# A change to a kernel

A Trainium2 kernel in raw Bass. Each change is traced through the code before it is run; then its result is given, and at the end why.

## The inputs

From the reference program:

~~~python
kernel_name = 'mk_recurrent_d1_jaxref_r8_3ea9d3'
~~~

The reference program's inputs, by name, type and shape:

~~~text
L0_attn_x: float32 [4, 512, 128]
L0_attn_Wq: float32 [8, 128, 128]
L0_attn_Wk: float32 [8, 128, 128]
L0_attn_Wv: float32 [8, 128, 128]
L0_ffn_ln_g: float32 [128]
L0_ffn_ln_b: float32 [128]
L0_ffn_w_qkv: float32 [3072, 128]
L0_ffn_w_lo: float32 [128, 1024]
L0_ffn_rt_q: float32 [2, 128]
L0_ffn_rt_kv: float32 [2, 128]
L0_ffn_qnorm_g: float32 [2, 128]
L0_ffn_cnorm_g: float32 [2, 128]
L0_ffn_null_kv: float32 [2, 2, 16, 1, 64]
L0_ffn_w_q: float32 [2, 1024, 128]
L0_ffn_w_kv: float32 [2, 2048, 128]
L0_ffn_w_out: float32 [2, 128, 1024]
~~~

## The kernel

This version passes the check below. Parts that the changes do not touch are left out, as marked.

~~~python
from contextlib import ExitStack
import numpy as np
import concourse.bass as bass
from concourse import mybir
P = 128
B, N, D = 4, 512, 128
BLK = N // P
NB = B * BLK
HA = 8
DH = 64
H = 16
PAIRS = H // 2
W = 64
NW = N // W
ON_ACT = (3, 4)
WQ = NW - 1
G = 2
NQ, NKV = 32, 128
NITER = 20
CTX = N - W
KV_W0 = 2
KV_ROWS = (WQ - KV_W0) * B * G
Q_ROWS = WQ * B * G
Q_AT = 64
NEG = -1.0e30
TAKEN = -3.0e38
EPS = [max(4.0 * 0.7**i, 0.03) for i in range(NITER + 1)]
LOWEST = -87.33655
SCALE = DH**-0.5
UNITS = 4
F32 = mybir.dt.float32
BF16 = mybir.dt.bfloat16
ALU = mybir.AluOpType
ACT = mybir.ActivationFunctionType
AX = mybir.AxisListType
def kv_row(w, g, b):
    return (w - KV_W0) * G * B + g * B + b
def q_row(w, g, b):
    return w * G * B + g * B + b
def shape_constants():
# ... lines 41 to 43 left out
    i = np.arange(P)
    c["causal"] = ((i[:, None] <= i[None, :]) / f(N)).astype(f)
    inv = (f(1.0) / np.power(f(10000.0), np.arange(0, DH, 2, dtype=f) / f(DH))).astype(f)
    ang = (np.arange(N, dtype=f)[:, None] * inv[None, :]).astype(f)
    cos, sin = np.cos(ang).astype(f), np.sin(ang).astype(f)
    by_block = lambda t: t.reshape(BLK, P, -1).transpose(1, 0, 2).copy()
    c["cos"] = by_block(np.concatenate([cos, cos], 1))
    c["sin"] = by_block(np.concatenate([-sin, sin], 1))
    q, k = np.arange(P)[:, None] % W, np.arange(P)[None, :]
    first = np.where(k <= q, 0.0, NEG)
    later = np.where((k >= q) & (k - W <= q), 0.0, NEG)
# ... lines 55 to 71 left out
    c["eps"] = np.tile(np.stack([1.0 / e, e]).astype(f)[None], (P, 1, 1))
    c["iota"] = np.tile(np.arange(1, P + 1, dtype=f), (P, 1))
    h4, qq = np.arange(P) // NQ, np.arange(P) % NQ
    c["own"] = (h4[:, None] == np.arange(H)[None, :] % 4).astype(f)
    c["fold"] = (qq[:, None] == np.arange(NQ)[None, :]).astype(f)
    return c
CONSTS = ["ident", "causal", "cos", "sin", "window", "rmask", "rinvk", "half", "eps", "iota", "own", "fold"]
def build(nc, dram, out):
    ctx = ExitStack()
    with ctx:
        def sb(name, shape, dt=F32):
            return ctx.enter_context(nc.sbuf_tensor(name, shape, dt))
        def sem(name):
            return ctx.enter_context(nc.semaphore(name))
# ... lines 86 to 114 left out
        NK = sb("NK", [P, G, H])
        NV = sb("NV", [H, G, D])
        wscr = sb("wscr", [P, 2, D])
        gscr = sb("gscr", [P, D])
        RS = sb("RS", [P, CTX])
        RU = sb("RU", [P, CTX])
        RE = sb("RE", [P, CTX])
# ... lines 122 to 132 left out
        rcount = sb("rcount", [P, BLK, G * B])
        rcnt = sb("rcnt", [P, BLK, B])
        EARLY = 14080
        early = sb("early", [P, EARLY])
        STAGE = 14720
        stage = sb("stage", [P, STAGE])
        def part(region, at, shape):
            size = int(np.prod(shape))
            names = "abcd"[:len(shape)]
            v = region[:, at:at + size]
            if len(shape) == 1:
                return v, at + size
            spec = f"p ({' '.join(names)}) -> p {' '.join(names)}"
            return v.rearrange(spec, **{n: s for n, s in zip(names, shape)}), at + size
# ... lines 147 to 216 left out
        oN, o = part(stage, o, [2, BLK, D])
        sN, o = part(stage, o, [2, BLK, D])
        assert o <= routed_weights, o
        o = routed_weights
# ... lines 221 to 223 left out
        qrep, o = part(stage, o, [WQ, 4, NQ])
        yN, o = part(stage, o, [2, BLK, D])
        eN, o = part(stage, o, [2, BLK, D])
        res, o = part(stage, o, [NB, D])
        assert o <= STAGE, o
# ... lines 229 to 237 left out
        ps = ctx.enter_context(nc.psum_tensor("ps", [P, 8, N], F32))
# ... lines 239 to 326 left out
        y_ready = sem("y_ready")
        sy_ready = sem("sy_ready")
        e_ready = sem("e_ready")
        res_in = sem("res_in")
        s_out = sem("s_out")
        N_CONST = len(CONSTS) - 1 + 7
        def at_least(eng, s, n):
            if not isinstance(n, int) or n > 0:
                eng.wait_ge(s, n)
        def sweep(eng, n, body):
            body(0, True, False)
            with eng.Fori(1, n - 1) as i:
                body(i, False, False)
            body(n - 1, False, True)
        def sequences(eng, body):
            body(0, 0, 0, None)
            for g in range(G):
                if g > 0:
                    body(g, 0, g * B, (g - 1, B - 1, g * B - 1))
                with eng.Fori(1, B) as b:
                    body(g, b, b + g * B, (g, b - 1, b + (g * B - 1)))
        LAST = (G - 1, B - 1, G * B - 1)
        A_STEPS = [[(m, m * P, m * P, (m + 1) * P) for m in range(BLK)],
# ... lines 350 to 353 left out
        STEP_HEADS = NITER // UNITS
# ... lines 355 to 385 left out
        def _(pool):
# ... lines 387 to 419 left out
            def head(h):
                at_least(pool, y_out, 4 * h)
                pool.tensor_copy(gscr[:], GA[:, h, :]).then_inc(g_loaded, 1)
# ... lines 423 to 430 left out
            pool.wait_ge(w_in, W_W2C + 8)
            def add(p, b, ahead):
                u = 4 * p + b + ahead
                k = (b + ahead) % 2
                pool.wait_ge(roped, u + 1)
                at_least(pool, qkT_out, u - 1)
                pool.tensor_tensor(rot[:, k].rearrange("p a b -> p (a b)"),
                                   r1[:, k].rearrange("p a b c -> p (a b c)"),
                                   r2[:, k].rearrange("p a b c -> p (a b c)"), ALU.add).then_inc(rot_in, 1)
            def w2_load(p):
                if not isinstance(p, int) or p > 0:
                    pool.wait_ge(out_out, 4 * p)
                pool.tensor_copy(wscr[:], W2B[:, bass.ts(p, 2), :]).then_inc(w2_loaded, 1)
            def pick_columns(b):
                if b == 0:
                    pool.wait_ge(qcode_in, 1)
                for j in range(BLK):
                    for g in range(G):
                        r = g * B + b
                        t = pool.tensor_scalar(OHQ[:, b * BLK + j, g * W:(g + 1) * W], iota[:, 0:W],
                                               qcode[:, j, r:r + 1], None, ALU.is_equal)
                t.then_inc(ohq_in, 1)
            add(0, 0, 0)
            add(0, 0, 1)
            def pair(p, first, last):
                for b in range(UNITS):
                    if not (last and b >= 2):
                        add(p, b, 2)
                    if b == 0:
                        w2_load(p)
                    if first:
                        pick_columns(b)
            sweep(pool, PAIRS, pair)
            pool.wait_ge(qsel_in, B)
            def onehots(g, b, it, k):
# ... lines 466 to 469 left out
                for c in range((k + 3) // 2):
# ... lines 471 to 473 left out
                    t = pool.tensor_scalar(OH[0:rows, k % 2, c, :], iota[0:rows, :], kvcol[0:rows, k % 2, c:c + 1],
                                           None, ALU.is_equal)
                t.then_inc(oh_in, 1)
                if rows < P:
# ... lines 478 to 492 left out
            for b in range(B):
                pool.wait_ge(y_ready, b + 1)
                pool.wait_ge(ft_in, 3 * b + 3)
                pool.tensor_tensor(sN[:, b % 2].rearrange("p j n -> p (j n)"),
                                   sN[:, b % 2].rearrange("p j n -> p (j n)"),
                                   yN[:, b % 2].rearrange("p j n -> p (j n)"), ALU.mult).then_inc(sy_ready, 1)
        @block.tensor
        def _(pe):
            def bank(i, n=1):
                return ps[:, i] if n == 1 else ps[:, i:i + n]
            def job(k):
                at_least(pe, prep_in, k - 3)
                return bank(4 + k % 4)
            def product(to, j, lhs, rhs):
                for k in range(4):
                    h = 8 * (j // 2) + 2 * k + j % 2
                    rows = slice(DH * (h % 2), DH * (h % 2 + 1))
                    t = pe.matmul(to[:, k * D:(k + 1) * D], lhs[rows, h // 2, :], rhs[rows, h // 2, :],
                                  start=True, stop=True)
                return t
# ... lines 513 to 561 left out
            def a_y(h, b, jobs=0):
                u = 4 * h + b
                pe.wait_ge(g_loaded, h + 1)
                at_least(pe, v_in, u)
                if jobs:
                    pe.wait_ge(w_in, jobs)
                pe.matmul(bank(7), gscr[:], xnT[:, b, :], start=True, stop=True).then_inc(y_out, 1)
            def a_v(h, b):
                u = 4 * h + b
                pe.wait_ge(y_in, u + 1)
                for k in range(BLK):
                    t = pe.matmul(ps[:, 7, k * D:(k + 1) * D], xnT[:, b, k * P:(k + 1) * P],
                                  wvT[:, bass.ds(h, 1), :].rearrange("p o d -> p (o d)"), start=True, stop=True)
                t.then_inc(v_out, 1)
            def a_scores(h, b, s):
                u = 4 * h + b
                if s == 0:
                    pe.wait_ge(y_in, u + 1)
                if s == 0:
                    at_least(pe, diag_in, u)
                else:
                    at_least(pe, relu_in, 2 * u + s - 2)
                for m, at, q0, q1 in A_STEPS[s]:
                    t = pe.matmul(ps[:, 4 + s, at:at + q1 - q0], xnT[:, b, m * P:(m + 1) * P],
                                  yT[:, b % 2, q0:q1], start=True, stop=True)
                t.then_inc(sc_out, 1)
            def a_sums(h, b, s):
                u = 4 * h + b
                if s == 0:
                    pe.wait_ge(v_in, u + 1)
                    pe.wait_ge(diag_in, u + 1)
                else:
                    pe.wait_ge(relu_in, 2 * u + s)
                for m, at, q0, q1 in A_STEPS[s]:
                    t = pe.matmul(ps[:, b, q0:q1], vN[:, b % 2, m, :], simA[:, b % 2, s, at:at + q1 - q0],
                                  start=False, stop=False, skip_group_check=True)
                return t
# ... lines 599 to 617 left out
            def close(b):
                pe.matmul(bank(b), identb[:], zerob[:], start=False, stop=True).then_inc(pv_done, 1)
            def b_project(p, b, ahead):
                u = 4 * p + b + ahead
                at_least(pe, roped, u)
                q, c = (p, b + ahead) if b + ahead < UNITS else (p + 1, b + ahead - UNITS)
                to = ps[:, 0:2].rearrange("p k (a n) -> p (k a) n", a=2)
                for k in range(BLK):
                    t = pe.matmul(to[:, k, :], xlnT[:, c, k * P:(k + 1) * P],
                                  wqk[:, bass.ds(q, 1), :].rearrange("p o n -> p (o n)"), start=True, stop=True)
                t.then_inc(qk_out, 1)
# ... lines 629 to 676 left out
            def b_turn(p, b, ahead):
                u = 4 * p + b + ahead
                k = (b + ahead) % 2
                pe.wait_ge(rot_in, u + 1)
                at_least(pe, pT_in, u - 1)
                for i in range(2):
                    for t4 in range(BLK):
                        t = pe.transpose(ps[:, 2 + i, t4 * P:(t4 + 1) * P], rot[:, k, t4, i * P:(i + 1) * P],
                                         ident[:])
                t.then_inc(qkT_out, 1)
# ... lines 687 to 699 left out
            def b_turn_probs(p, b, ahead_turned):
                u = 4 * p + b
                for w in range(NW):
                    if w % 4 == 0:
                        pe.wait_ge(norm_in, 2 * u + 1 + w // 4)
                        if ahead_turned and w == 0:
                            pe.wait_ge(qT_in, 2 * u + 4)
                        elif ahead_turned:
                            pe.wait_ge(kT_in, u + 2)
                    t = pe.transpose(ps[:, 2 + w // 4, (w % 4) * P:(w % 4 + 1) * P], pB[:, b % 2, w, :], ident[:])
                t.then_inc(pT_out, 1)
            def b_mix(p, b, i):
                u = 4 * p + b
                pe.wait_ge(pT_in, u + 1)
                at_least(pe, ax_in, 2 * u + i)
                for k in range(4):
                    w = 4 * i + k
                    t = pe.matmul(ps[:, 6, k * P:(k + 1) * P], xln[:, b * 7 + max(w - 1, 0), :],
                                  pTB[:, b % 2, w, :], start=True, stop=True)
                t.then_inc(ax_out, 1)
            def b_out(p, b, i):
                u = 4 * p + b
                if i == 0:
                    pe.wait_ge(w2_loaded, p + 1)
                    at_least(pe, loc_in, u)
                pe.wait_ge(ax_in, 2 * u + i + 1)
                for hf in range(2):
                    t = pe.matmul(ps[:, 7, i * N // 2:(i + 1) * N // 2].rearrange("p (w q) -> p w q", q=W),
                                  wscr[:, hf, :], axB[:, b % 2, 4 * i:4 * i + 4, hf * W:(hf + 1) * W],
                                  start=(hf == 0), stop=(hf == 1))
                if i == 1:
                    t.then_inc(out_out, 1)
            def pick_queries(b):
                pe.wait_ge(ohq_in, b + 1)
                if b < 2:
                    pe.wait_ge(roped, UNITS * PAIRS)
                else:
                    pe.wait_ge(qsel_in, b - 1)
                for j in range(BLK):
                    t = pe.matmul(ps[:, b % 2, j * P:(j + 1) * P], xhat[:, b * BLK + j, :],
                                  OHQ[:, b * BLK + j, :], start=True, stop=True)
                t.then_inc(qsel_out, 1)
# ... lines 742 to 745 left out
            def pair(p, first, last):
                for b in range(UNITS):
                    before = (p, b - 1) if b > 0 else (None if first else (p - 1, UNITS - 1))
                    b_scores(p, b)
                    turned = not (last and b == UNITS - 1)
                    if not (last and b >= 2):
                        b_project(p, b, 2)
                    if before:
                        b_mix(*before, 0)
                    if last and b >= 2:
                        pick_queries(2 * b - 4)
                        pick_queries(2 * b - 3)
                    if turned:
                        b_turn(p, b, 1)
                    if before:
                        b_mix(*before, 1)
                        b_out(*before, 0)
                        b_out(*before, 1)
                    if turned:
                        b_turn_probs(p, b, turned)
# ... lines 766 to 768 left out
            def gather(b, it, k):
                at_least(pe, xt_in, it * 6 + k)
                if k > 0:
                    at_least(pe, oh_in, it * 5 + k)
                n = 1 if k == 0 else (k + 3) // 2
                for c in range(n):
                    rows = P if k == 0 else min(P, W * (k + 2) - c * P)
                    onehot = ident[:] if k == 0 else OH[0:rows, k % 2, c, :]
                    t = pe.matmul(ps[:, 4, 0:D], onehot,
                                  xhat[0:rows, bass.ds(b * BLK + c, 1), :].rearrange("p o d -> p (o d)"),
                                  start=(c == 0), stop=(c == n - 1))
                t.then_inc(gx_out, 1)
            def turn(it, k):
                at_least(pe, xn_in, it * 6 + k + 1)
                pe.transpose(ps[:, 4, P:2 * P], XN[:, k, :], ident[:]).then_inc(xt_out, 1)
            def expand(g, b, it, s):
                if s > 1:
                    at_least(pe, (u_act, u_dve)[s % 2], it * 4 + s // 2)
                elif s == 0:
                    at_least(pe, cout_in, it - 1)
                for i in range(2):
                    t = pe.matmul(ps[:, s % 2, i * WQ * NQ:(i + 1) * WQ * NQ], G2[:, g * H + 2 * s + i, :],
                                  qsel[:, g, bass.ds(b, 1), NQ:].rearrange("p o n -> p (o n)"),
                                  start=True, stop=True)
                t.then_inc(u_out, 1)
            def nulls(g, it):
                at_least(pe, rep_in, it + 1)
                pe.wait_ge(u_dve, it * 4 + 4)
                for w in range(WQ):
                    t = pe.matmul(ps[:, 1, w * H:(w + 1) * H], qrep[:, w].rearrange("p r q -> p (r q)"),
                                  NK[:, g, :], start=True, stop=True)
                t.then_inc(null_out, 1)
# ... lines 801 to 814 left out
            def turn_probs(it, w):
                pe.wait_ge(cnorm_in, it * WQ + w + 1)
                at_least(pe, cpT_in, it * WQ + w)
                for hg in range(4):
                    t = pe.transpose(ps[:, 3, hg * P:(hg + 1) * P], pC[:, w % 3, hg, :], ident[:])
                t.then_inc(cpT_out, 1)
            def mix(it, w):
                n = W if w == 0 else P
                pe.wait_ge(cpT_in, it * WQ + w + 1)
                at_least(pe, cax_in, it * WQ + w)
                pe.matmul(ps[:, 2, :], XN[0:n, max(w - 1, 0), :], pTC[0:n, w % 2, :],
                          start=True, stop=True).then_inc(cax_out, 1)
            def null_probs(it):
                pe.wait_ge(pn16_in, it + 1)
                for w in range(WQ):
                    t = pe.matmul(ps[0:H, 1, 256 + w * NQ:256 + (w + 1) * NQ],
                                  pn16[:, 4 * w:4 * w + 4, :].rearrange("p a b -> p (a b)"), fold[:],
                                  start=True, stop=True)
                t.then_inc(pnT_out, 1)
            def project(g, it, part):
                if part == 0:
                    pe.wait_ge(cax_in, it * WQ + WQ)
                for h in range(part * H // 2, (part + 1) * H // 2):
                    pe.matmul(ps[:, 0, 0:WQ * NQ], W2C[:, g * H + h, :],
                              axC[:, h].rearrange("p w q -> p (w q)"), start=(h == 0), stop=False)
                if part == 1:
                    pe.wait_ge(pnT_in, it + 1)
                    pe.matmul(ps[:, 0, 0:WQ * NQ], NV[:, g, :], pnT[:], start=False, stop=True).then_inc(cout_out, 1)
# ... lines 843 to 919 left out
            def spread(b):
                pe.wait_ge(ft_in, 3 * b + 3)
                at_least(pe, y_ready, b)
                for j in range(BLK):
                    to = slice(j * P, (j + 1) * P)
                    pe.matmul(ps[:, 5, to], OHS[:, b % 2, j, :], oN[:, b % 2, j, :], start=True, stop=False)
                    t = pe.matmul(ps[:, 5, to], loc[:, b, to], ident[:], start=False, stop=True)
                t.then_inc(fin_out, 1)
            g, _, it = LAST
            turn_probs(it, 5)
            turn_back(0)
            mix(it, 4)
            turn_probs(it, 6)
            spread(0)
            mix(it, 5)
            null_probs(it)
            turn_back(1)
            mix(it, 6)
            spread(1)
            turn_back(2)
            project(g, it, 0)
            spread(2)
            turn_back(3, late=False)
            project(g, it, 1)
            pe.wait_ge(cout_in, G * B)
            turn_back(3, early=False)
            spread(3)
        @block.scalar
        def _(act):
            act.preload_act_table_set("natural_log_exp_and_others")
            act.wait_ge(s_var, 1)
            act.activation(tmp3[:, 0, :], var3[:, 0, :], ACT.Ln)
            act.drain()
            act.activation(rs3[:, 0, :], tmp3[:, 0, :], ACT.Exp, scale=-0.5).then_inc(s_ln, 1)
            def job(k):
                act.wait_ge(prep_out, k + 1)
                return ps[:, 4 + k % 4, :]
            def evacuate(j0, n, to):
                for j in range(n):
                    act.activation(to[:, 4 * j:4 * j + 4, :], job(j0 + j).rearrange("p (a b) -> p a b", b=D),
                                   ACT.Copy).then_inc(prep_in, 1)
            def by_half(to, j):
                at = 8 * (j // 2) + j % 2
                return to[:, at:at + 7:2, :]
            def evacuate_w2b(j0, j1):
                for j in range(j0, j1):
                    act.activation(by_half(W2B, j), job(J_W2B + j).rearrange("p (a b) -> p a b", b=D),
                                   ACT.Copy).then_inc(prep_in, 1)
            evacuate(J_GA, 2, GA)
            evacuate_w2b(0, 2)
            act.wait_ge(s_var, 2)
            act.activation(tmp3[:, 1:3, :], var3[:, 1:3, :], ACT.Ln)
            act.drain()
            act.activation(rs3[:, 1:3, :], tmp3[:, 1:3, :], ACT.Exp, scale=-0.5).then_inc(s_ln, 1)
            evacuate_w2b(2, 4)
            act.wait_ge(s_const, 16 * N_CONST)
            for b in range(B):
                act.activation(xnT[:, b, :], job(J_XNT + b), ACT.Copy).then_inc(prep_in, 1)
            for b in range(B):
                act.activation(xlnT[:, b, :], job(J_XLNT + b), ACT.Identity, bias=lnb[:, 0:1],
                               scale=lng[:, 0:1]).then_inc(prep_in, 1)
            evacuate(J_XLN, 7, xln)
            act.activation(cgs[:], cg[:], ACT.Copy, scale=SCALE)
            act.wait_ge(r_start, 1)
            def descend(i, first=False):
                if not first:
                    act.wait_ge(r_u, i)
                act.activation(RE[:], rmask[:] if first else RU[:], ACT.Exp, scale=eps[:, 0, bass.ds(i, 1)],
                               accum_out=rsum[:])
                act.drain()
                act.activation(rln[:], rsum[:], ACT.Ln, scale=rinvk[:, 0:1]).then_inc(r_l, 1)
            def a_y(h, b):
                act.wait_ge(y_out, 4 * h + b + 1)
                act.activation(yT[:, b % 2, :], ps[:, 7, :], ACT.Copy).then_inc(y_in, 1)
            def a_relu(h, b, s):
                act.wait_ge(sc_out, 3 * (4 * h + b) + s + 1)
                n = (N, 2 * P)[s - 1]
                act.activation(simA[:, b % 2, s, 0:n], ps[:, 4 + s, 0:n], ACT.Relu,
                               scale=1.0 / N).then_inc(relu_in, 1)
            def weights(job):
                act.wait_ge(w_out, job + 1)
                blocks = ps[:, 7, :].rearrange("p (a b) -> p a b", b=D)
                if job == W_NULL:
                    for g in range(G):
                        act.activation(NK[:, g, :], ps[:, 7, g * H:(g + 1) * H], ACT.Copy, scale=qg[:, g:g + 1])
                    t = act.activation(NV[:], ps[0:H, 7, P:P * (1 + G)].rearrange("p (g d) -> p g d", g=G), ACT.Copy)
                else:
                    to, gain, j = (G2, qg, job) if job < W_NULL else (W2C, cg, job - W_W2C)
                    g = j * G // 8
                    t = act.activation(by_half(to, j), blocks, ACT.Copy, scale=gain[:, g:g + 1])
                t.then_inc(w_in, 1)
            a_y(0, 0)
            def head(h, first=False, last=False, steps=False, jobs=None):
                for b in range(UNITS):
                    if not (last and b == UNITS - 1):
                        a_y(*((h, b + 1) if b < UNITS - 1 else (h + 1, 0)))
                    end = last and b == UNITS - 1
                    if end:
                        weights(jobs + 2 * b)
                    a_relu(h, b, 1)
                    if jobs is not None:
                        weights(jobs + 2 * b + end)
                    a_relu(h, b, 2)
                    if steps:
                        descend(4 * h + b, first=(first and b == 0))
                    if jobs is not None and not end:
                        weights(jobs + 2 * b + 1)
                if jobs == 0:
                    weights(W_NULL)
            head(0, first=True, steps=True, jobs=0)
            with act.Fori(1, STEP_HEADS) as h:
                head(h, steps=True)
            with act.Fori(STEP_HEADS, HA - 1) as h:
                head(h)
            head(HA - 1, last=True, jobs=W_W2C)
            def b_turned(p, b, ahead):
                u = 4 * p + b + ahead
                act.wait_ge(qkT_out, u + 1)
                at_least(act, sim_out, 2 * u)
                q = ps[:, 2, :].rearrange("p (w q) -> p w q", q=W)
                for hf in range(2):
                    rows = slice(DH * hf, DH * (hf + 1))
                    act.activation(qbd[rows, :, W * hf:W * (hf + 1)], q[rows], ACT.Copy,
                                   scale=SCALE).then_inc(qT_in, 1)
            def b_exp(p, b, i):
                u = 4 * p + b
                act.wait_ge(max_in, 2 * u + i + 1)
                if i == 0:
                    at_least(act, pT_out, u - 1)
                for w in range(4 * i, 4 * i + 4):
                    t = act.activation(pB[:, b % 2, w, :], ps[:, 4 + w // 4, (w % 4) * P:(w % 4 + 1) * P], ACT.Exp,
                                       bias=nmB[:, b % 2, w:w + 1], accum_out=rsB[:, b % 2, w:w + 1])
                t.then_inc(exp_in, 1)
            def b_mixed(p, b, i):
                u = 4 * p + b
                act.wait_ge(ax_out, 2 * u + i + 1)
                if i == 0:
                    at_least(act, out_out, u - 1)
                act.activation(axB[:, b % 2, 4 * i:4 * i + 4, :],
                               ps[:, 6, :].rearrange("p (w n) -> p w n", n=P), ACT.Copy).then_inc(ax_in, 1)
            act.wait_ge(qbd_zero, 1)
            b_turned(0, 0, 0)
            def pair(p, first, last):
                for b in range(UNITS):
                    before = (p, b - 1) if b > 0 else (None if first else (p - 1, UNITS - 1))
                    b_exp(p, b, 0)
                    b_exp(p, b, 1)
                    if before:
                        b_mixed(*before, 0)
                        b_mixed(*before, 1)
                    if not (last and b == UNITS - 1):
                        b_turned(p, b, 1)
            sweep(act, PAIRS, pair)
            end = (PAIRS - 1, UNITS - 1)
            def gathered(it, k):
                act.wait_ge(gx_out, it * 6 + k + 1)
                act.activation(XN[:, k, :], ps[:, 4, 0:D], ACT.Copy).then_inc(xn_in, 1)
            def turned(it, k):
                act.wait_ge(xt_out, it * 6 + k + 1)
                act.activation(XT[:, k % 2, :], ps[:, 4, P:2 * P], ACT.Copy).then_inc(xt_in, 1)
            def expanded(g, it, s):
                act.wait_ge(u_out, it * 8 + s + 1)
                act.activation(U[:, :, 2 * s:2 * s + 2, :].rearrange("p w h q -> p h w q"),
                               ps[:, 0, 0:2 * WQ * NQ].rearrange("p (h w q) -> p h w q", h=2, q=NQ),
                               ACT.Copy, scale=cgs[:, g:g + 1]).then_inc(u_act, 1)
            def probs(it, w):
                n, k = (W if w == 0 else P), w % 3
                act.wait_ge(cmax_in, it * WQ + w + 1)
                for hg in range(4):
                    act.activation(pC[:, k, hg, 0:n], ps[:, 5 + k, hg * P:hg * P + n], ACT.Exp,
                                   bias=nmC[:, k, hg:hg + 1], accum_out=rsC[:, k, hg:hg + 1])
                act.activation(pnC[:, 4 * w:4 * w + 4], dnC[:, k, :], ACT.Exp).then_inc(cexp_in, 1)
            def probs_turned(it, w):
                n = W if w == 0 else P
                act.wait_ge(cpT_out, it * WQ + w + 1)
                at_least(act, cax_out, it * WQ + w - 1)
                act.activation(pTC[0:n, w % 2, :], ps[0:n, 3, :], ACT.Copy).then_inc(cpT_in, 1)
            def mixed(it, w):
                act.wait_ge(cax_out, it * WQ + w + 1)
                act.activation(axC[:, :, w, :], ps[:, 2, :].rearrange("p (h q) -> p h q", q=NQ),
                               ACT.Copy).then_inc(cax_in, 1)
            def projected(g, b, it):
                act.wait_ge(cout_out, it + 1)
                act.activation(oT[:, bass.ds(b, 1), 0, g, NQ:].rearrange("p o s -> p (o s)"), ps[:, 0, 0:NQ], ACT.Copy)
                act.activation(oT[:, bass.ds(b, 1), 1:, g, :].rearrange("p o j s -> p (o j) s"),
                               ps[:, 0, NQ:WQ * NQ].rearrange("p (j s) -> p j s", s=W),
                               ACT.Copy).then_inc(cout_in, 1)
            def sequence(g, b, it, before):
                if before:
                    mixed(before[2], 3)
                gathered(it, 0)
                expanded(g, it, 0)
                turned(it, 0)
                expanded(g, it, 2)
                if before:
                    mixed(before[2], 4)
                else:
                    b_mixed(*end, 0)
                expanded(g, it, 4)
                gathered(it, 1)
                if before:
                    mixed(before[2], 5)
                else:
                    b_mixed(*end, 1)
                turned(it, 1)
                expanded(g, it, 6)
                if before:
                    mixed(before[2], 6)
                gathered(it, 2)
                probs(it, 0)
                turned(it, 2)
                probs(it, 1)
                probs(it, 2)
                if before:
                    projected(*before)
                else:
                    act.wait_ge(oT_zero, 1)
                for w in range(WQ - 3):
                    if w + 3 <= 5:
                        gathered(it, w + 3)
                    if w > 0:
                        mixed(it, w - 1)
                    if w + 3 <= 5:
                        turned(it, w + 3)
                    if w + 1 in ON_ACT:
                        probs_turned(it, w + 1)
                    probs(it, w + 3)
            sequences(act, sequence)
            def turned_back(b, parts=(0, 1, 2)):
                for i in parts:
                    t, k = ((OHS, 4), (sN, 7), (oN, 6))[i]
                    act.wait_ge(ft_out, 3 * b + i + 1)
                    if i == 0:
                        at_least(act, fin_out, b - 1)
                    if i == 1:
                        at_least(act, res_in, b - 1)
                    act.activation(t[:, b % 2], ps[:, k, :].rearrange("p (j n) -> p j n", j=BLK),
                                   ACT.Copy).then_inc(ft_in, 1)
            def exps(b):
                act.wait_ge(y_ready, b + 1)
                at_least(act, res_in, b - 1)
                act.activation(eN[:, b % 2], yN[:, b % 2], ACT.Exp, scale=-1.0).then_inc(e_ready, 1)
            it = LAST[2]
            mixed(it, 3)
            turned_back(0)
            mixed(it, 4)
            exps(0)
            mixed(it, 5)
            turned_back(1)
            mixed(it, 6)
            exps(1)
            turned_back(2)
            turned_back(3, (0,))
            exps(2)
            turned_back(3, (1,))
            projected(*LAST)
            turned_back(3, (2,))
            exps(3)
        @block.vector
        def _(dve):
            def rsqrt_step(n0, n1):
                r, v, t = rs3[:, n0:n1], var3[:, n0:n1], tmp3[:, n0:n1]
                dve.tensor_tensor(t, r, r, ALU.mult)
                dve.drain()
                dve.tensor_tensor(t, t, v, ALU.mult)
                dve.drain()
                dve.tensor_scalar(t, t, -0.5, 1.5, ALU.mult, ALU.add)
                dve.drain()
                dve.tensor_tensor(r, r, t, ALU.mult)
                dve.drain()
            for b in range(B):
                dve.wait_ge(s_x[b], 16)
                for k in range(b * BLK, (b + 1) * BLK):
                    dve.bn_stats(stats[:, k, :], x[:, k, :])
            dve.drain()
            for k in range(NB):
                dve.bn_aggr(mv[:, k, :], stats[:, k, :])
            dve.drain()
            dve.tensor_scalar(var3[:, 0, :], mv[:, :, 1], 1e-5, None, ALU.add).then_inc(s_var, 1)
            dve.wait_ge(s_ln, 1)
            rsqrt_step(0, 1)
            for k in range(NB):
                t = dve.tensor_scalar(xn[:, k, :], x[:, k, :], mv[:, k, 0:1], rs3[:, 0, k:k + 1],
                                      ALU.subtract, ALU.mult)
                if k % BLK == BLK - 1:
                    t.then_inc(s_xn, 1)
            dve.tensor_tensor(tmp3[:, 0, :], rs3[:, 0, :], rs3[:, 0, :], ALU.mult)
            dve.drain()
            dve.tensor_tensor(tmp3[:, 0, :], tmp3[:, 0, :], mv[:, :, 1], ALU.mult)
            dve.drain()
            dve.tensor_scalar(var3[:, 1, :], tmp3[:, 0, :], 1e-5, None, ALU.add)
            dve.tensor_scalar(var3[:, 2, :], tmp3[:, 0, :], 1e-24 / D, 2.0**40, ALU.max, ALU.mult).then_inc(s_var, 1)
            dve.wait_ge(s_ln, 2)
            rsqrt_step(1, 3)
            for k in range(NB):
                t = dve.tensor_scalar(xh2[:, k, :], xn[:, k, :], rs3[:, 1, k:k + 1], None, ALU.mult)
                if k % BLK == BLK - 1:
                    t.then_inc(s_xh2, 1)
            for k in range(NB):
                t = dve.tensor_scalar(xhat[:, k, :], xn[:, k, :], rs3[:, 2, k:k + 1], 2.0**20, ALU.mult, ALU.mult)
            t.then_inc(s_xhat, 1)
            dve.wait_ge(s_const, 16 * N_CONST)
            dve.memset(RS[:], 0.0)
            dve.drain()
            qrows = slice(Q_AT, Q_AT + Q_ROWS)
            dve.tensor_copy(RS[qrows, W:], rmask[qrows, W:])
            dve.wait_ge(logits, 2)
            dve.tensor_tensor(RS[0:KV_ROWS, :], ps[0:KV_ROWS, 0, 0:CTX], rmask[0:KV_ROWS, :], ALU.add)
            dve.tensor_copy(RS[qrows, 0:W], ps[qrows, 1, 0:W])
            dve.drain()
            dve.tensor_reduce(rsmax[:], RS[:], AX.X, ALU.max)
            dve.memset(rm[:], 0.0)
            dve.drain()
            dve.nop().then_inc(r_start, 1)
            def new_bound(i):
                dve.wait_ge(r_l, i + 1)
                dve.tensor_scalar(rna[:], rln[:], eps[:, 1, bass.ds(i, 1)], rm[:, 0:1], ALU.mult, ALU.add)
                dve.drain()
            def descend(i):
                new_bound(i - 1)
                dve.tensor_tensor(rm[:], rsmax[:], rna[:], ALU.min)
                dve.drain()
                dve.tensor_scalar(RU[:], RS[:], rna[:, 0:1], rm[:, 0:1], ALU.min, ALU.subtract).then_inc(r_u, 1)
            def pick(rows, n):
                dve.max(rm8[rows, :], RU[rows, 0:n])
                dve.drain()
                dve.match_replace(RU[rows, 0:n], rm8[rows, :], RU[rows, 0:n], TAKEN)
                dve.drain()
            def a_v(h, b):
                dve.wait_ge(v_out, 4 * h + b + 1)
                dve.tensor_copy(vN[:, b % 2], ps[:, 7, :].rearrange("p (k d) -> p k d", d=D)).then_inc(v_in, 1)
            def a_diag(h, b):
                dve.wait_ge(sc_out, 3 * (4 * h + b) + 1)
                blocks = lambda t: t.rearrange("p (m n) -> p m n", n=P)
                dve.scalar_tensor_tensor(out=blocks(simA[:, b % 2, 0, :]), in0=blocks(ps[:, 4, :]), scalar=0.0,
                                         in1=causal[:].unsqueeze(1).broadcast_to([P, BLK, P]),
                                         op0=ALU.max, op1=ALU.mult).then_inc(diag_in, 1)
            a_v(0, 0)
            def exponents():
                new_bound(NITER - 1)
                dve.tensor_scalar(RU[:], RS[:], rna[:, 0:1], 0.0, ALU.subtract, ALU.min)
                dve.drain()
                dve.tensor_scalar(RU[:], RU[:], 1.0 / EPS[NITER], LOWEST, ALU.mult, ALU.max)
                dve.drain()
            def number():
                dve.tensor_scalar(RS[:], RU[:], TAKEN / 2, None, ALU.is_lt)
                dve.drain()
                dve.memset(RU[:], 1.0)
                dve.drain()
                dve.tensor_tensor_scan(RE[:], RU[:], RS[:], 0.0, ALU.mult, ALU.add)
                dve.drain()
                dve.scalar_tensor_tensor(out=RE[:], in0=RE[:], scalar=half[:, 0:1], in1=RS[:], op0=ALU.add, op1=ALU.mult)
                dve.drain()
                for i in range(2):
                    t = dve.tensor_scalar(qhalf[qrows, i * W:(i + 1) * W], RE[qrows, 0:W], half[qrows, i + 1:i + 2],
                                          None, ALU.mult)
                t.then_inc(codes, 1)
            def sums(b):
                dve.wait_ge(pv_done, b + 1)
                dve.tensor_tensor(sT[:, b, :], ps[:, b, :], xnT[:, b, :], ALU.add).then_inc(sT_in, 1)
            PICK_UNITS = (HA - 1 - STEP_HEADS) * UNITS
            assert NKV // 8 == 2 * PICK_UNITS
            def head(h, first=False, steps=False, picks=False, last=False):
                for b in range(UNITS):
                    a_diag(h, b)
                    if picks:
                        pick(slice(0, KV_ROWS), CTX)
                    if not (last and b == UNITS - 1):
                        a_v(*((h, b + 1) if b < UNITS - 1 else (h + 1, 0)))
                    if steps and not (first and b == 0):
                        descend(4 * h + b)
                    if picks:
                        pick(slice(0, KV_ROWS), CTX)
                        if b % (UNITS * PICK_UNITS // (NQ // 8) // UNITS) == 0:
                            pick(qrows, W)
                    if last:
                        if b == 0:
                            number()
                        else:
                            sums(b - 1)
            head(0, first=True, steps=True)
            with dve.Fori(1, STEP_HEADS) as h:
                head(h, steps=True)
            exponents()
            with dve.Fori(STEP_HEADS, HA - 1) as h:
                head(h, picks=True)
            head(HA - 1, last=True)
            def b_rope(p, b, ahead):
                u = 4 * p + b + ahead
                k, c = (b + ahead) % 2, (b + ahead) % UNITS
                dve.wait_ge(qk_out, u + 1)
                at_least(dve, rot_in, u - 1)
                src = ps[:, 0:2].rearrange("p k (a h e) -> p (k a) h e", a=2, e=DH)
                e2 = DH // 2
                table = lambda t, lo, n: t[:, :, lo:lo + n].unsqueeze(2).broadcast_to([P, BLK, 4, n])
                dve.tensor_tensor(r1[:, k], src, table(cos, 0, DH), ALU.mult)
                dve.tensor_tensor(r2[:, k, :, :, 0:e2], src[:, :, :, e2:DH], table(sin, 0, e2), ALU.mult)
                dve.tensor_tensor(r2[:, k, :, :, e2:DH], src[:, :, :, 0:e2], table(sin, e2, e2),
                                  ALU.mult).then_inc(roped, 1)
            def b_kturned(p, b, ahead):
                u = 4 * p + b + ahead
                dve.wait_ge(qkT_out, u + 1)
                at_least(dve, sim_out, 2 * u)
                dve.tensor_copy(kT, ps[:, 3, :]).then_inc(kT_in, 1)
            dve.wait_ge(w_in, W_NULL + 1)
            b_rope(0, 0, 0)
            sums(UNITS - 1)
            dve.wait_ge(code_out, 1)
            dve.memset(kvcode[:, 3], 0.0)
            dve.drain()
            dve.tensor_copy(kvcode[:, 0:3, :], ps[:, 4, 0:3 * KV_ROWS].rearrange("p (c r) -> p c r", c=3))
            dve.tensor_copy(kvcode[0:W, 3, :], ps[0:W, 4, 3 * KV_ROWS:4 * KV_ROWS])
            dve.tensor_copy(qrow_t[:], ps[:, 5, 0:Q_ROWS])
            dve.drain()
            gb = G * B
            dve.tensor_copy(qcode[:, 0, :], qrow_t[:, 0:gb])
            odd_even = qrow_t[:, gb:].rearrange("p (j o r) -> p j o r", o=2, r=gb)
            dve.tensor_tensor(qcode[:, 1:, :], odd_even[:, :, 0, :], odd_even[:, :, 1, :], ALU.add)
            dve.drain()
            b_kturned(0, 0, 0)
            dve.tensor_scalar(rcount[:], qcode[:], 0.5, None, ALU.is_gt).then_inc(qcode_in, 1)
            dve.drain()
            dve.tensor_tensor(rcnt[:], rcount[:, :, 0:B], rcount[:, :, B:], ALU.add)
            dve.drain()
            dve.tensor_scalar(rcnt[:], rcnt[:], 1.0, None, ALU.add)
            dve.drain()
            dve.reciprocal(rcnt[:], rcnt[:])
            def b_max(p, b):
                for i in range(2):
                    dve.wait_ge(sim_out, 2 * (4 * p + b) + i + 1)
                    dve.tensor_reduce(nmB[:, b % 2, 4 * i:4 * i + 4], ps[:, 4 + i].rearrange("p (w n) -> p w n", n=P),
                                      AX.X, ALU.max, negate=True).then_inc(max_in, 1)
            def b_norm(p, b, i):
                ws = slice(4 * i, 4 * i + 4)
                dve.wait_ge(exp_in, 2 * (4 * p + b) + i + 1)
                dve.reciprocal(riB[:, ws], rsB[:, b % 2, ws])
                dve.drain()
                dve.tensor_tensor(pB[:, b % 2, ws], pB[:, b % 2, ws],
                                  riB[:, ws].unsqueeze(2).broadcast_to([P, 4, P]), ALU.mult).then_inc(norm_in, 1)
            def b_probs(p, b):
                u = 4 * p + b
                dve.wait_ge(pT_out, u + 1)
                at_least(dve, ax_out, 2 * u - 2)
                dve.tensor_copy(pTB[:, b % 2], ps[:, 2:4].rearrange("p k (w n) -> p (k w) n", n=P)).then_inc(pT_in, 1)
            def b_add(p, b):
                dve.wait_ge(out_out, 4 * p + b + 1)
                dve.tensor_tensor(loc[:, b, :], loc[:, b, :], ps[:, 7, :], ALU.add).then_inc(loc_in, 1)
            dve.wait_ge(pv_done, B)
            dve.wait_ge(loc_zero, 1)
            def picked(b):
                dve.wait_ge(qsel_out, b + 1)
                dve.tensor_copy(qsel[:, :, b, :].rearrange("p g (j s) -> p g j s", s=W),
                                ps[:, b % 2, :].rearrange("p (j g s) -> p g j s", g=G, s=W)).then_inc(qsel_in, 1)
            b_rope(0, 0, 1)
            def pair(p, first, last):
                for b in range(UNITS):
                    before = (p, b - 1) if b > 0 else (None if first else (p - 1, UNITS - 1))
                    b_max(p, b)
                    b_norm(p, b, 0)
                    if not (last and b >= 2):
                        b_rope(p, b, 2)
                    else:
                        picked(2 * b - 4)
                        picked(2 * b - 3)
                    if not (last and b == UNITS - 1):
                        b_kturned(p, b, 1)
                    b_norm(p, b, 1)
                    if before:
                        b_add(*before)
                    if not (last and b == UNITS - 1):
                        b_probs(p, b)
            sweep(dve, PAIRS, pair)
            end = (PAIRS - 1, UNITS - 1)
            dve.memset(pC[:, 0], 0.0)
            def expanded(g, it, s):
                dve.wait_ge(u_out, it * 8 + s + 1)
                dve.tensor_scalar(U[:, :, 2 * s:2 * s + 2, :].rearrange("p w h q -> p h w q"),
                                  ps[:, 1, 0:2 * WQ * NQ].rearrange("p (h w q) -> p h w q", h=2, q=NQ),
                                  cgs[:, g:g + 1], None, ALU.mult).then_inc(u_dve, 1)
            def null_logits(it):
                dve.wait_ge(null_out, it + 1)
                dve.tensor_tensor(ntmp, ps[:, 1, 0:WQ * H].rearrange("p (w h) -> p w h", h=H),
                                  own[:].unsqueeze(1).broadcast_to([P, WQ, H]), ALU.mult)
                dve.drain()
                dve.tensor_reduce(nsC[:], ntmp.rearrange("p w (a b) -> p (w a) b", b=4), AX.X, ALU.add,
                                  negate=True)
                dve.drain()
                dve.tensor_scalar(nsC[:], nsC[:], SCALE, None, ALU.mult).then_inc(null_in, 1)
                dve.drain()
            def maxima(it, w):
                n, k = (W if w == 0 else P), w % 3
                dve.wait_ge(csim_out, it * WQ + w + 1)
                nm = nmC[:, k, :]
                null = nsC[:, 4 * w:4 * w + 4]
                dve.tensor_reduce(nm, ps[:, 5 + k, :].rearrange("p (h n) -> p h n", n=P)[:, :, 0:n], AX.X,
                                  ALU.max, negate=True)
                dve.drain()
                dve.tensor_tensor(nm, nm, null, ALU.min)
                dve.drain()
                dve.tensor_tensor(dnC[:, k, :], nm, null, ALU.subtract).then_inc(cmax_in, 1)
            def norms(it, w):
                n, k = (W if w == 0 else P), w % 3
                dve.wait_ge(cexp_in, it * WQ + w + 1)
                at = slice(4 * w, 4 * w + 4)
                dve.tensor_tensor(riC[:, at], rsC[:, k, :], pnC[:, at], ALU.add)
                dve.drain()
                dve.reciprocal(riC[:, at], riC[:, at])
                dve.drain()
                dve.tensor_tensor(pC[:, k, :, 0:n], pC[:, k, :, 0:n],
                                  riC[:, at].unsqueeze(2).broadcast_to([P, 4, n]), ALU.mult).then_inc(cnorm_in, 1)
            def probs_turned(it, w):
                n = W if w == 0 else P
                dve.wait_ge(cpT_out, it * WQ + w + 1)
                at_least(dve, cax_out, it * WQ + w - 1)
                dve.tensor_copy(pTC[0:n, w % 2, :], ps[0:n, 3, :]).then_inc(cpT_in, 1)
            def spread_null(it):
                dve.drain()
                dve.tensor_tensor(pnall[:], pnC[:], riC[:], ALU.mult)
                dve.drain()
                at_least(dve, pnT_out, it)
                dve.tensor_tensor(pn16[:], pnall[:].unsqueeze(2).broadcast_to([P, WQ * 4, 4]),
                                  own[:, 0:4].unsqueeze(1).broadcast_to([P, WQ * 4, 4]),
                                  ALU.mult).then_inc(pn16_in, 1)
            def null_turned(it):
                dve.wait_ge(pnT_out, it + 1)
                dve.tensor_copy(pnT[:], ps[0:H, 1, 256:256 + WQ * NQ]).then_inc(pnT_in, 1)
            def sequence(g, b, it, before):
                expanded(g, it, 1)
                if before:
                    pit = before[2]
                    norms(pit, 6)
                    probs_turned(pit, 5)
                else:
                    b_probs(*end)
                expanded(g, it, 3)
                if before:
                    probs_turned(pit, 6)
                    spread_null(pit)
                expanded(g, it, 5)
                expanded(g, it, 7)
                if not before:
                    b_add(*end)
                null_logits(it)
                maxima(it, 0)
                maxima(it, 1)
                norms(it, 0)
                maxima(it, 2)
                if before:
                    null_turned(pit)
                norms(it, 1)
                probs_turned(it, 0)
                for w in range(WQ - 3):
                    maxima(it, w + 3)
                    norms(it, w + 2)
                    if w + 1 not in ON_ACT:
                        probs_turned(it, w + 1)
            sequences(dve, sequence)
            it = LAST[2]
            norms(it, 6)
            probs_turned(it, 5)
            spread_null(it)
            probs_turned(it, 6)
            def mean(b):
                dve.wait_ge(fin_out, b + 1)
                at_least(dve, sy_ready, b - 1)
                dve.tensor_tensor(yN[:, b % 2], ps[:, 5, :].rearrange("p (j n) -> p j n", j=BLK),
                                  rcnt[:, :, b:b + 1].broadcast_to([P, BLK, D]), ALU.mult).then_inc(y_ready, 1)
            mean(0)
            null_turned(it)
            for b in range(B):
                k = b % 2
                dve.wait_ge(e_ready, b + 1)
                dve.tensor_scalar(eN[:, k], eN[:, k], 1.0, None, ALU.add)
                dve.drain()
                dve.reciprocal(eN[:, k], eN[:, k])
                if b + 2 < B:
                    mean(b + 1)
                dve.wait_ge(sy_ready, b + 1)
                dve.drain()
                dve.tensor_tensor(eN[:, k], sN[:, k], eN[:, k], ALU.mult)
                dve.drain()
                dve.tensor_tensor(res[:, b * BLK:(b + 1) * BLK, :], eN[:, k], x[:, b * BLK:(b + 1) * BLK, :],
                                  ALU.add).then_inc(res_in, 1)
                if b + 2 == B:
                    mean(b + 1)
def kernel(L0_attn_x, L0_attn_Wq, L0_attn_Wk, L0_attn_Wv, L0_ffn_ln_g, L0_ffn_ln_b, L0_ffn_w_qkv, L0_ffn_w_lo,
           L0_ffn_rt_q, L0_ffn_rt_kv, L0_ffn_qnorm_g, L0_ffn_cnorm_g, L0_ffn_null_kv, L0_ffn_w_q, L0_ffn_w_kv,
           L0_ffn_w_out):
    import concourse.bacc as _bacc
    from concourse.bass_utils import run_bass_kernel_spmd as _run
    a = lambda t: np.asarray(t)
    inner = H * DH
    qkv = a(L0_ffn_w_qkv)
    rows = lambda w: w.reshape(PAIRS, P, D).transpose(1, 0, 2)
    grouped = lambda w: w.reshape(G * PAIRS, P, D).transpose(1, 0, 2)
    kv, null = a(L0_ffn_w_kv), a(L0_ffn_null_kv)
    arrays = {
        "x": a(L0_attn_x), "Wq": a(L0_attn_Wq), "Wk": a(L0_attn_Wk),
        "WvT": a(L0_attn_Wv).transpose(2, 0, 1),
        "ln_g": a(L0_ffn_ln_g).reshape(D, 1), "ln_b": a(L0_ffn_ln_b).reshape(D, 1),
        "wqk": qkv[:2 * inner].reshape(2, PAIRS, P, D).transpose(3, 1, 0, 2).reshape(D, PAIRS, 2 * P),
        "bv": rows(qkv[2 * inner:]), "bo": rows(a(L0_ffn_w_lo).T),
        "qg": a(L0_ffn_qnorm_g).T, "cg": a(L0_ffn_cnorm_g).T,
        "rt_q": a(L0_ffn_rt_q).T, "rt_kv": a(L0_ffn_rt_kv).T,
        "cq": grouped(a(L0_ffn_w_q)), "ck": grouped(kv[:, :inner]), "cv": grouped(kv[:, inner:]),
        "co": grouped(a(L0_ffn_w_out).transpose(0, 2, 1)),
        "null": null.reshape(2, G, PAIRS, P).transpose(3, 0, 1, 2),
        **shape_constants(),
    }
    arrays = {f"in_{k}": np.ascontiguousarray(v) for k, v in arrays.items()}
    nc = _bacc.Bacc("TRN2", target_bir_lowering=False, num_devices=1)
    dram = {k[3:]: nc.dram_tensor(k, v.shape, mybir.dt.from_np(v.dtype), kind="ExternalInput").ap()
            for k, v in arrays.items()}
    out = nc.dram_tensor("out", (B, N, D), F32, kind="ExternalOutput").ap()
    build(nc, dram, out)
    r = _run(nc, [arrays], core_ids=[0])
    return r.results[0]["out"]
~~~

## The check

Each version is built for the chip and then run in the instruction-level simulator with its race detector on. The run must end, and the outputs must be finite and agree with the reference within bounds. A version can fail by a data race, a semaphore race, a deadlock, NaN or inf, wrong values, a read of memory that it has not written, or a refusal by the build. The simulator fills memory that was never written with NaN and refuses most reads of bytes that still belong to an earlier tile.

## Change 1, to the kernel above

~~~diff
--- before.py
+++ after.py
@@ -1057,6 +1057,7 @@
                     at_least(act, out_out, u - 1)
                 act.activation(axB[:, b % 2, 4 * i:4 * i + 4, :],
                                ps[:, 6, :].rearrange("p (w n) -> p w n", n=P), ACT.Copy).then_inc(ax_in, 1)
+            act.preload_act_table_set("exp_and_others")
             act.wait_ge(qbd_zero, 1)
             b_turned(0, 0, 0)
             def pair(p, first, last):
@@ -1158,7 +1159,7 @@
             def exps(b):
                 act.wait_ge(y_ready, b + 1)
                 at_least(act, res_in, b - 1)
-                act.activation(eN[:, b % 2], yN[:, b % 2], ACT.Exp, scale=-1.0).then_inc(e_ready, 1)
+                act.activation(eN[:, b % 2], yN[:, b % 2], ACT.Tanh).then_inc(e_ready, 1)
             it = LAST[2]
             mixed(it, 3)
             turned_back(0)
@@ -1341,7 +1342,7 @@
             dve.drain()
             dve.tensor_tensor(rcnt[:], rcount[:, :, 0:B], rcount[:, :, B:], ALU.add)
             dve.drain()
-            dve.tensor_scalar(rcnt[:], rcnt[:], 1.0, None, ALU.add)
+            dve.tensor_scalar(rcnt[:], rcnt[:], 1.0, 2.0, ALU.add, ALU.mult)
             dve.drain()
             dve.reciprocal(rcnt[:], rcnt[:])
             def b_max(p, b):
@@ -1489,15 +1490,12 @@
             for b in range(B):
                 k = b % 2
                 dve.wait_ge(e_ready, b + 1)
-                dve.tensor_scalar(eN[:, k], eN[:, k], 1.0, None, ALU.add)
-                dve.drain()
-                dve.reciprocal(eN[:, k], eN[:, k])
+                dve.wait_ge(sy_ready, b + 1)
+                dve.scalar_tensor_tensor(out=eN[:, k], in0=eN[:, k], scalar=1.0, in1=sN[:, k], op0=ALU.add, op1=ALU.mult)
                 if b + 2 < B:
                     mean(b + 1)
-                dve.wait_ge(sy_ready, b + 1)
-                dve.drain()
-                dve.tensor_tensor(eN[:, k], sN[:, k], eN[:, k], ALU.mult)
-                dve.drain()
+                else:
+                    dve.drain()
                 dve.tensor_tensor(res[:, b * BLK:(b + 1) * BLK, :], eN[:, k], x[:, b * BLK:(b + 1) * BLK, :],
                                   ALU.add).then_inc(res_in, 1)
                 if b + 2 == B:
~~~

### Trace

1. The hunks in order.
   - ACT, before `act.wait_ge(qbd_zero, 1)`: adds `preload_act_table_set("exp_and_others")`.
   - ACT `exps`: `Exp, scale=-1.0` becomes `Tanh`, from `yN[:, b % 2]` to `eN[:, b % 2]`, still incrementing `e_ready`.
   - DVE `rcnt`: the add of 1.0 gains a multiply by 2.0 before the reciprocal.
   - DVE tail: the +1, drain, reciprocal, multiply and two drains go. One `scalar_tensor_tensor` on `eN` and `sN` replaces them, `wait_ge(sy_ready, b + 1)` moves ahead of it, and `mean(b + 1)` or `drain()` stands before the add into `res`.

2. Table set: is every later ACT function in it? After the preload, the ACT code uses `ACT.Copy` (`b_turned`, `b_mixed`, `gathered`, `expanded` and others), `ACT.Exp` (`b_exp`, `probs`) and `ACT.Tanh` (`exps`). The `Ln` calls sit in the prologue and in `descend`, which runs in heads 0 to 4 of the first phase, before the preload. `Identity` and `Relu` are earlier too. The Trainium skill, on ScalarE activation LUTs, lists exp and tanh together in `exp_and_others`, with copy as filler in every set. The preload is outside the `sweep` loop and runs once. No function is missing.

3. Arithmetic. Let n be the count in `rcnt` before the add. The new value is 1/(2(n+1)), so `mean` writes yN = y/2 where y was the old mean. ACT writes tanh(y/2) = 2·sig(y) − 1. The pool computes sN = sN·yN = s·y/2. The new DVE line gives (tanh(y/2)+1)·s·y/2 = 2·sig(y)·s·y/2 = s·y·sig(y). The old code gave s·y/(1+exp(−y)), the same number. The two-operation `tensor_scalar` evaluates (n+1)·2 in order. The printed reader of `rcnt` is `mean` alone. Values agree if the accesses are ordered.

4. Legality of the new operation. `eN[:, k]` and `sN[:, k]` are [P, BLK, D] = [128, 4, 128] F32 parts of `stage` in SBUF, both from partition 0, so both inputs start in one quadrant. The scalar is an immediate, and `out` equals `in0` element for element. The same method with ALU.max and ALU.mult is used in `a_diag`. No PSUM input is involved. Nothing is refused here.

5. Does moving `sy_ready` ahead of `mean(b + 1)` close a cycle?
   - b=0: `sy_ready` 1 needs `y_ready` 1 (from `mean(0)`, before the loop) and `ft_in` 3 (from `turned_back(0)`). Both precede independently. `mean(1)` then needs `fin_out` 2, from `spread(1)`, which needs `ft_in` 6 and `y_ready` 1. ACT reaches `turned_back(1)` after `exps(0)`, without needing `res_in`.
   - b=1: `e_ready` 2 needs `y_ready` 2, given by `mean(1)`; `sy_ready` 2 needs `ft_in` 6 also. `mean(2)` needs `fin_out` 3, hence `ft_in` 9. `turned_back(2)` needs `res_in` 1 for its part 1, which iteration 0 has given.
   - b=2: `e_ready` 3 and `sy_ready` 3 need `y_ready` 3 and `ft_in` 9. The add gives `res_in` 3, then `mean(3)` waits for `fin_out` 4.
   - b=3: `spread(3)` needs `ft_in` 12; `turned_back(3, (1,))` needs `res_in` 2, already met. `exps(3)` needs `y_ready` 4 and `res_in` 2.
   The inside of `turn_back` is left out; no printed wait makes a cycle.

6. Buffers reused by other engines. `exps(2)` overwrites `eN[:, 0]` after `at_least(act, res_in, 1)`, so after the add of b=0. `turned_back(2)` overwrites `sN[:, 0]` after the same count, so after the `scalar_tensor_tensor` read, which precedes the add. `mean(b + 1)` overwrites the other half of `yN`: at b=1 it writes `yN[:, 0]`, last read by the pool (`sy_ready` ≥ 1) and by `exps(0)` (`e_ready` ≥ 2 was waited). Those accesses are ordered.

7. The removed drains: what orders the `eN` write and its read on DVE? For b=2 and b=3 the sequence is `scalar_tensor_tensor(out=eN[:, 0 or 1])`, `dve.drain()`, then `tensor_tensor(res, eN, x)`. The drain closes it.
   For b=0 the sequence is `scalar_tensor_tensor` writing `eN[:, 0]`, then `mean(1)`, then the add reading `eN[:, 0]`. `mean(1)` holds `wait_ge(fin_out, 2)`, `at_least(sy_ready, 0)`, which emits nothing, and one `tensor_tensor` writing `yN[:, 1]` with `then_inc(y_ready, 1)`. There is no drain. The `scalar_tensor_tensor` has no `then_inc` at all.

8. Can the waits inside `mean` carry that order indirectly? At b=0, `fin_out` 2 comes from PE after `ft_in` 6 and `y_ready` 1. Neither depends on the b=0 `scalar_tensor_tensor`: `y_ready` 1 was posted by `mean(0)`, before it. At b=1, `fin_out` 3 depends on `ft_in` 9, hence on `res_in` 1 through `turned_back(2)`, and on `y_ready` 2; `res_in` 1 and `y_ready` 2 are posted by DVE instructions no later than the add of iteration 0 and neither by the new write of `eN[:, 1]`. `sy_ready` 1 is older as well. So no chain reaches either write.

9. Does the intervening DVE operation order it? The Trainium skill, on VectorE, says that the automatic pipeline flush does not make a same-engine read-after-write safe, and that a semaphore or one intervening DVE operation removed the stale reads measured on the chip. By that, the chip would likely return right values here. That is a measured effect of timing and not a dependency in the program. The check has a race detector, and how it judges an intervening operation is not stated. The surrounding code offers a hint: the old tail drained after `mean(b + 1)`. The pair at b=0 is the first without either ordering device.

10. Weighing. Table set, arithmetic, legality, progress and cross-engine reuse close. The remaining fault is the read of `eN[:, 0]` by the add into `res` at b=0, repeated at b=1 for `eN[:, 1]`: no drain and no wait whose chain reaches the write lies between write and read, only `mean` with its unrelated operation. A detector that takes order from drains and semaphores would report a race there, on every schedule. One that credits in-order execution across an intervening operation would let it through. The forecast is a data race, with real doubt on that one rule.

Verdict before the run: it fails with a data race (chance of passing: 38 in 100).

### Result

The version failed with a data race.

~~~text
RaceCondition: Single-core race (core 0)
READ(stage) without proper synchronization with prior op WRITE(stage) which is DVE instruction #1130, but this READ is only synchronized with DVE instructions through #1128.
Prior Instruction I-5835 : DVE TensorScalarPtr wait:S[sy_ready]>=1 out=[dt.float32@stage_set+10304:[[14720, 128], [1, 512]]] in=[dt.float32@stage_set+10304:[[14720, 128], [1, 512]], 1, dt.float32@stage_set+4208:[[14720, 128], [1, 512]]] op0=AluOpType.add reverse0=False op1=AluOpType.mult reverse1=False apply_transpose=False is_tensor_scalar_addr=False is_scalar_tensor_tensor=True is_tensor_tensor_scan=False negate_second_output=False 
Current Instruction I-5838 : DVE TensorTensor out=[dt.float32@stage_set+11328:[[14720, 128], [1, 512]]] in=[dt.float32@stage_set+10304:[[14720, 128], [1, 512]], dt.float32@x_set:[[2048, 128], [1, 512]]] op=AluOpType.add  update:S[res_in]++1
~~~

## Trying a fix

Step 7 found this: I-5835, DVE #1130, is the `scalar_tensor_tensor` writing `eN[:, 0]` (stage+10304); I-5838 is the add into `res`, synchronized only through #1128. The `else` before `dve.drain()` leaves b=0 and b=1 uncovered; the drain must run every iteration, after any `mean(b + 1)`.

~~~diff
--- before.py
+++ after.py
@@ -1495,6 +1495,5 @@
                 if b + 2 < B:
                     mean(b + 1)
-                else:
-                    dve.drain()
+                dve.drain()
                 dve.tensor_tensor(res[:, b * BLK:(b + 1) * BLK, :], eN[:, k], x[:, b * BLK:(b + 1) * BLK, :],
                                   ALU.add).then_inc(res_in, 1)
~~~

Every iteration now drains between the write of `eN[:, k]` and the add into `res`, which closes both b=0 and b=1. A drain adds no semaphore count, no space and no cross-engine wait, so progress is as in step 5. The add's `res_in` still follows the completed read of `sN[:, k]`. What remains is a fault hidden until now, perhaps in a later reuse of `yN` or in the values from `Tanh`; neither looks likely. Chance of passing: 93 in 100.

The patched version passed the check.

The run confirms that the patched version passes the check as a whole; it was not run on a chip. The patch cures the fault for the check by supplying a real order, and keeps every other line of the change. At b=0 and b=1 the drain also waits for the `tensor_tensor` of `mean(b + 1)`, whose output the add into `res` does not read. The try says that the drain must come after any `mean(b + 1)`, which is too strict: a drain directly after the `scalar_tensor_tensor` would also lie between the write and the read (not run).

## Why change 1 failed

The deciding rule comes from the two runs together: an unrelated DVE instruction between a write and its read gives no order in the race detector; a drain does. Before the change, a `dve.drain()` stood directly between the multiply into `eN` and the add for every b.

The VectorE page of the Trainium skill says that one intervening DVE op removed the stale reads it measured. `mean(1)` is such an op, so a chip is likely unharmed; not run.

On a chip. Only the checker objects to this; by the code and the pages no harm to the result on a chip follows (not run).

The trace in hindsight. Steps 7 and 8 decided it and hold: the `else` drain misses b=0 and b=1, and no semaphore chain reaches the write of `eN`.

Step 9 left open how the detector judges an intervening operation and leaned on a hint from the old tail. The result settles that: `mean(1)` earned no credit. The pair at b=1 has the same shape, though the message does not name it. Step 5 noted that the inside of `turn_back` is left out; the pass of the patched version shows no deadlock there in simulation.

To carry over. When a vector chain is fused and its drains are removed, check in every branch and trip that a drain, or a wait whose chain reaches the write, lies between a write and its same-engine read. An unrelated instruction in between does not satisfy this race detector.
